# A change to a kernel

A Trainium2 kernel in raw Bass. Each change is traced through the code before it is run; then its result is given, and at the end why.

## The inputs

The reference program's inputs, by name, type and shape:

~~~text
L0_attn_hidden_states: float32 [4, 512, 512]
L0_attn_Wq: float32 [512, 2048]
L0_attn_Wk: float32 [512, 2048]
L0_attn_Wv: float32 [512, 2048]
L0_attn_Wo: float32 [2048, 512]
L0_attn_bo: float32 [512]
L0_ffn_gate_w: float32 [8, 512]
L0_ffn_gate_proj_w: float32 [8, 256, 512]
L0_ffn_up_proj_w: float32 [8, 256, 512]
L0_ffn_down_proj_w: float32 [8, 512, 256]
L0_c: float32 [4, 512]
L0_wmod: float32 [512, 3072]
L1_attn_W_in: float32 [1024, 512]
L1_attn_W_out: float32 [512, 1024]
L1_attn_A_theta: float32 [2, 512, 16]
L1_attn_B_real: float32 [2, 512, 16]
L1_attn_B_imag: float32 [2, 512, 16]
L1_attn_C_real: float32 [2, 512, 16]
L1_attn_C_imag: float32 [2, 512, 16]
L1_attn_norm_w: float32 [512]
L1_ffn_w_gate: float32 [512, 2048]
L1_ffn_w_up: float32 [512, 2048]
L1_ffn_w_down: float32 [2048, 512]
L1_c: float32 [4, 512]
L1_wmod: float32 [512, 3072]
~~~

## The kernel

This version passes the check below. Parts that the changes do not touch are left out, as marked.

~~~python
import math
from contextlib import ExitStack
import concourse.bass as bass
from concourse import mybir
F32 = mybir.dt.float32
F32R = mybir.dt.float32r
BF16 = mybir.dt.bfloat16
I32 = mybir.dt.int32
U32 = mybir.dt.uint32
ALU = mybir.AluOpType
ACT = mybir.ActivationFunctionType
AX_X = mybir.AxisListType.X
P = 128
NB = 4
S = 512
H = 512
NT = S // P
NC = H // P
GA = 8
GE = 8
# ... lines 21 to 28 left out
R_GA0, R_GB0, R_G1, R_R1, R_GB1, R_SB0, R_CB0 = range(7)
N_ROWS = 7
# ... lines 31 to 38 left out
STATS = [(2, 0), (2, 1), (2, 2), (2, 3), ("y", 0), (3, 0), ("y", 1), (3, 1), ("y", 2), (3, 2), ("y", 3), (3, 3)]
# ... lines 40 to 44 left out
MT = P
SLOTS = (2 * NB * S + GE * (MT - 1)) // MT
HS_ROWS = GE * CAP + NB * S
ZERO_ROWS = HS_ROWS // (4 * (GA - 2))
# ... lines 49 to 51 left out
NY = 4
NS = 8
SPARE = NY * P
# ... lines 55 to 121 left out
RING = plan_ring()
# ... lines 123 to 131 left out
    tail = tail_of(stage, g, b)
# ... lines 133 to 157 left out
def build(nc, x_in, wa, wbe, wdn, winout, coef, cT, wmod0, wmod1, gwT, bo, norm_w, out, rows_d_):
    rows_d = nc.dram_tensor("mod_rows_d", (N_ROWS, NB, H), F32, kind="Internal").ap()
    hs_d = nc.dram_tensor("hs_d", (HS_ROWS, HP), F32, kind="Internal").ap()
    u_d = nc.dram_tensor("u_d", (SPARE + NB * S, H), F32, kind="Internal").ap()
    ws_d = nc.dram_tensor("ws_d", (GE, 2, 6, P, 512), F32, kind="Internal").ap()
    with ExitStack() as ctx:
        def sb(name, shape, dt=F32):
            return ctx.enter_context(nc.sbuf_tensor(name, shape, dt))
        def sem(name):
            return ctx.enter_context(nc.semaphore(name))
# ... lines 168 to 170 left out
        row = sb("row", [P, 2, H])
        xnb = sb("xnb", [P, NT * HP])
        xn = xnb[:, 0:NT * H].rearrange("p (t n) -> p t n", t=NT)
        ident = sb("ident", [P, P])
        modc = sb("modc", [P, 4, 2, NC, NB])
        scT = sb("scT", [P, 2, NC, NB])
        cTs = sb("cTs", [P, 2, NC, NB])
        kcoef = sb("kcoef", [P, 8])
        gcol = sb("gcol", [P, NC, NB])
        st6 = sb("st6", [P, NT, 6])
        mv = sb("mv", [P, NT, 2])
        ve = sb("ve", [P, NT])
        tiny = sb("tiny", [P, 1])
        na = sb("na", [P, NT])
# ... lines 185 to 191 stand in the diff
        gwr = sb("gwr", [P, NC, 8])
        m4 = sb("m4", [P, 2, NT])
        mark = sb("mark", [1, len(MOD_PARTS)])
        def shared(makers):
            outs = []
            for maker in makers:
                with ExitStack() as part:
                    outs.append(maker(lambda name, shape, dt=F32: part.enter_context(
                        nc.sbuf_tensor(name, shape, dt))))
            return outs
        def over_hT(a):
            return (a("hg", [P, 3, HP]), a("hts", [P, 2, 2, NC, MT], F32R), a("sgs", [P, 2, 256]),
                    a("pps", [P, 2, 256]), a("at", [P, 2, 2, 2, MT], F32R),
                    a("mst", [P, 8, 1024]), a("tab", [1, 5, TABW], I32), a("sm", [P, NS, 4]))
        (hT, hF, (hg, hts, sgs, pps, at, mst, tab, sm)) = shared(
            [lambda a: a("hT", [P, 2, NC, NB * S], F32R), lambda a: a("hF", [P, NC, NB * S]), over_hT])
        hold1 = sb("hold1", [P, 16384])
        def weights(a):
# ... lines 210 to 215 stand in the diff
            return a("before_x0", [P, 4096]), a("x0", [P, 2, NT, H])
        def over_h1(a):
# ... lines 218 to 225 stand in the diff
        def over_a(a):
            return (a("kt", [P, 2, 2, 256], F32R), a("vt", [P, 2, 2, 2, VW], F32R), a("qt", [P, 2, 2, S], F32R),
                    a("ot", [P, 2, 2, S], F32R), a("kvb", [P, 2, 2, P], F32R), a("rr", [P, 2, S]),
                    a("bor", [P, H]), a("colrow", [NB, H]), a("kvs", [P, 2, VW]))
        def over_ot(a):
            return a("before_num", [P, 5136]), a("num", [P, 2, S])
# ... lines 232 to 245 stand in the diff
        wq = W1b[:, 0:2048].rearrange("p (s c n) -> p s c n", s=2, c=NC)
        wo = W1b[:, 2048:4096].rearrange("p (s c n) -> p s c n", s=2, c=2)
        esp = W2[:, :].rearrange("p (x s n) -> p x s n", x=2, s=2)
# ... lines 249 to 254 stand in the diff
        def scratch(at_, *shape):
            size = math.prod(shape)
            v = stage[:, 1, at_:at_ + size]
# ... lines 258 to 262 left out
        pmask, base, desc = scratch(0, NT + 1, 8), scratch(40, 8), scratch(48, 8)
# ... lines 264 to 285 left out
        bank = [ctx.enter_context(nc.psum_tensor(f"bank{i}", [P, 512], F32)) for i in range(8)]
# ... lines 287 to 309 left out
        row_stored = [sem(f"mod_row_stored{i}") for i in range(N_ROWS)]
# ... lines 311 to 320 left out
        ring_read = sem("ring_read")
        ring_done = sem("ring_done")
# ... lines 323 to 367 left out
        at_lo = sem("b_act_lo")
        dn_full = sem("b_down_full")
        y_evac = sem("b_slot_out_weighted")
# ... lines 371 to 377 stand in the diff
        m_loaded = sem("m_loaded")
        m_scaled = sem("m_scaled")
        m_full = sem("m_full")
# ... lines 381 to 403 left out
        def _(sp):
            sp.dma_start(cTs[:, :, :, :], cT).then_inc(c_loaded, 16)
            def mod_load(i):
                if i > 0:
                    sp.wait_ge(ring_full, RING[("mod", i - 1, "row")] + 1)
                layer, part = MOD_PARTS[i]
                sp.dma_start(mw[:, :], (wmod0, wmod1)[layer][part]).then_inc(mw_loaded, 16)
# ... lines 411 to 414 left out
            def wa_slice(g, j):
                raw(split_a_at(g, j), stage[:, j % 2, :],
                    wa[bass.ds(g, 1), :, j, :].rearrange("a p n -> p (a n)")).then_inc(stage_full[j % 2], 16)
            def we_slice(g, j):
                if j < 3:
                    dst = stage[:, j % 2, :]
                    src = wbe[bass.ds(g - 1, 1), :, j * 1024:(j + 1) * 1024].rearrange("a p n -> p (a n)")
                else:
                    dst = stage[:, 1, :].rearrange("p (e n) -> p e n", e=2)
                    src = wbe[GE - 2:GE, :, bass.ds((g - 1) * 512, 512)].rearrange("e p n -> p e n")
                raw(split_e_at(g, j), dst, src).then_inc(stage_full[j % 2], 16)
            def we_store(g, j):
                x = j % 2
                sp.wait_ge(split_done, split_e_at(g, j) + 1)
                for half in (HI, LO):
# ... lines 430 to 433 left out
                    else:
                        sp.dma_start(ws_d[GE - 2:GE, half, bass.ds(g - 1, 1), :, :].rearrange("e a p n -> p (e a) n"),
                                     esp[:, x, half, :].rearrange("p (e n) -> p e n", e=2).bitcast(F32)) \
                            .then_inc(e_stored[x], 16)
            def zero_rows(g, b):
                sp.wait_ge(zero_ready, 1)
                dst = hs_d[bass.ds(((g - 1) * NB + b) * ZERO_ROWS, ZERO_ROWS), :]
                sp.dma_start(dst.rearrange("(p r) n -> p (r n)", p=P).rearrange("p (k m) -> p k m", k=8),
                             bor[:, 0:ZW].unsqueeze(1).to_broadcast([P, 8, ZW])).then_inc(zero_done, 16)
            def load_x_again(b):
                if b < 2:
                    sp.wait_ge(e_stored[0], 64 * (GA - 2))
                    sp.wait_ge(e_stored[1], 64 * (GA - 2))
                else:
# ... lines 448 to 460 stand in the diff
                    sp.wait_ge(ring_done, RING[("tail", *LAST_A)] + NT)
                elif e == 1:
                    sp.wait_ge(ring_full, RING[("tail", *LAST_A)] + NT)
                    sp.wait_ge(sc_done[1], 16 * 2 * NT)
                    sp.wait_ge(w_all, 16)
                else:
                    end = sp.value_load(tab[0:1, TAB_END, e - 2:e - 1], min_val=1, max_val=SLOTS)
                    sp.wait_ge(w_all, 16 * e)
                    sp.wait_ge(dn_full, end)
                sp.dma_start(WB[:, e % 2, :, :].bitcast(F32).rearrange("p s (c n) -> p (s c) n", n=512),
                             ws_d[e].rearrange("s c p n -> p (s c) n")).then_inc(w_all, 16)
            def mrow_load(b):
                if b == 0:
                    sp.wait_ge(split_done, BASE_D)
                    sp.wait_ge(row_stored[R_CB0], 16)
                    sp.wait_ge(row_stored[R_SB0], 16)
                else:
                    sp.wait_ge(xn_ready, ln_index(1, b - 1) + 1)
                for k, kind in enumerate((R_CB0, R_SB0)):
                    sp.dma_start(mrow[:, k, :], rows_d[kind, b, :].partition_broadcast(P)).then_inc(bmrow_full, 16)
            def wd_slice(g, j):
                raw(split_d_at(g, j), stage[:, j % 2, :],
                    wdn[bass.ds(g, 1), :, j, :].rearrange("a p n -> p (a n)")).then_inc(stage_full[j % 2], 16)
            def pro():
                for part in (SA, CA):
                    sp.dma_start(wm[:, part, :], wmod0[part]).then_inc(wm_loaded[part], 16)
# ... lines 487 to 491 left out
                sp.dma_start(bor[:, :], bo.partition_broadcast(P)).then_inc(bo_loaded, 16)
            def step_a(g, b):
# ... lines 494 to 508 left out
                if last:
                    if b == 0:
                        load_x_again(0)
# ... lines 512 to 527 stand in the diff
                    we_slice(g, 1)
                if b == 1:
                    we_slice(g, 2)
                    we_store(g, 0)
# ... lines 532 to 536 left out
                    wa_slice(g + 1, 1)
                    we_store(g, 3)
                if b == 3:
                    wa_slice(g + 1, 2)
# ... lines 541 to 551 stand in the diff
                load_expert(2)
# ... lines 553 to 558 stand in the diff
                    load_expert(e)
            def back():
# ... lines 561 to 567 stand in the diff
                        crow_load(0)
                wd_slice(0, 2)
                wd_slice(0, 3)
            def crow_load(b):
                if b == 0:
                    sp.wait_ge(row_stored[R_R1], 16)
                else:
                    sp.wait_ge(y_read, NT * b)
                sp.dma_start(crow[:, :], rows_d[R_R1, b, :].partition_broadcast(P)).then_inc(crow_full, 16)
# ... lines 577 to 588 left out
            def store(b):
                sp.wait_ge(ring_done, RING[("tail", "D", GD - 1, b)] + NT)
                sp.dma_start(out[b].rearrange("(t p) n -> p t n", p=P),
                             x[:, b * NT:(b + 1) * NT, :]).then_inc(out_stored, 16)
            def epi():
                store(3)
                sp.wait_ge(out_stored, 16 * NB)
                for stored in row_stored:
                    sp.wait_ge(stored, 16)
            walk(sp, pro, step_a, front, slots, back, step_c, step_d, epi)
        @block.tensor
        def _(pe):
# ... lines 601 to 608 left out
            def ring_slot(n, par):
                if not (isinstance(n, int) and n < 2):
                    pe.wait_ge(ring_read, n - 1)
                return TAIL[par]
            def par_of(stage, g, b, t):
                base = RING[("tail", stage, g if isinstance(g, int) else 1, b)]
# ... lines 615 to 627 left out
            def ln_part(ln, i):
# ... lines 629 to 635 left out
                if t == 0:
                    pe.wait_ge(ring_read, n if k == 2 or b == 0 else n - 1)
# ... lines 638 to 640 left out
            def need_h(k, b):
                pe.wait_ge(ring_done, ln_end(k, b))
# ... lines 643 to 673 left out
            def mod_products(g, b, place):
                for i, use in mod_uses(g, b, place):
# ... lines 676 to 678 left out
                    else:
                        pe.wait_ge(ring_read, RING[("mod", i, "row")] + 1)
# ... lines 681 to 686 left out
            def pro():
# ... lines 688 to 690 left out
                for part in (SA, CA):
                    pe.wait_ge(wm_loaded[part], 16)
                    mod_product(bank[part], wm[:, part, :], 0).then_inc(mrow_full, 1)
# ... lines 694 to 826 left out
            def down(i):
                pe.wait_ge(at_lo, i + 1)
                if i >= 2:
                    pe.wait_ge(y_evac, i - 1)
# ... lines 831 to 847 left out
            def back():
                pe.wait_ge(m_scaled, 8)
                for half, banks in ((0, (0, 1)), (1, (4, 5))):
                    if half == 0:
                        pe.wait_ge(s_p, SLOTS)
# ... lines 853 to 860 left out
            def step_c(b):
                if b == 0:
                    pe.wait_ge(m_lo, 4)
                    pe.wait_ge(y_evac, SLOTS)
                pe.wait_ge(dg_lo, NC * (b + 1))
                for t in range(NT):
# ... lines 867 to 870 left out
                    if n < 2:
                        pe.wait_ge(ring_read, ln_at(2, 0, 2 + n) + 1)
                    else:
                        pe.wait_ge(res_read, n - 1)
                    for c in range(NC):
                        if t == 0:
                            pe.wait_ge(ring_done, ln_at(2, b, c) + 1)
# ... lines 878 to 928 left out
        def _(act):
            def load_row(stage_, g, b):
                kind = {"A": R_GA0, "D": R_GB1}[stage_]
                if b == 0 and isinstance(g, int) and g == (GA - 1 if stage_ == "A" else 0):
                    act.wait_ge(row_stored[kind], 16)
                if stage_ == "A":
# ... lines 935 to 941 stand in the diff
                    act.wait_ge(ring_read, RING[("tail", stage_, g - 1, b + 2)] + NT)
                else:
                    act.wait_ge(ring_read, g * (NB * NT) + (RING[("tail", stage_, 1, b + 2)] - 2 * NB * NT + NT))
                act.dma_start(row[:, b % 2, :], rows_d[kind, b, :].partition_broadcast(P)) \
                    .then_inc(row_full[b % 2], 16)
            def wsplit(count, j, dst):
                act.wait_ge(stage_full[j % 2], count)
                act.activation(dst, stage[:, j % 2, :], ACT.Copy).then_inc(split_hi, 1)
            def split_a(g, j):
                dst = (W1a[:, 0:1024], W1a[:, 1024:2048], W1b[:, 0:1024], W1b[:, 2048:3072])[j]
                if isinstance(g, int) and g == 0:
                    wsplit(16 * (j // 2 + 1), j, dst)
# ... lines 954 to 957 left out
            def split_d(g, j):
                w = (W1a, W1a, W1b, W1b)[j] if j < 4 else None
                dst = w[:, (j % 2) * 2048:(j % 2) * 2048 + 1024] if j < 4 else \
                    W2[:, (j - 4) * 1024:(j - 3) * 1024]
                wsplit(g * 48 + (8 * BASE_D + 16 * (j // 2 + 1)), j, dst)
            def ln_out(ln, half):
# ... lines 964 to 969 left out
                elif k == 1:
                    act.wait_ge(ring_done, RING[("mod", 8, "col")] + 1)
                if n0 > 0:
                    act.wait_ge(ring_read, n0)
                for i in range(2):
                    ln_out_chunk(ln, 2 * half + i)
            def ln_out_chunk(ln, c):
# ... lines 977 to 979 left out
                if n >= 2:
                    act.wait_ge(ring_done, n - 1)
                if k == 1:
                    act.activation(hF[:, c, b * S:(b + 1) * S], TAIL[n % 2][:, :], ACT.Copy) \
                        .then_inc(ring_read, 1)
                    return
                act.activation(tmp[:, n % 2, :], ln_bank(n)[:, :], ACT.Identity,
                               scale=modc[:, k, 1, c, b:b + 1], bias=modc[:, k, 0, c, b:b + 1]) \
                    .then_inc(ring_read, 1)
                act.wait_ge(ring_read, n + 1)
# ... lines 990 to 1010 left out
            def out_hi(s, pair):
                act.wait_ge(o_num, s * 2 + (pair - 1))
                act.activation(ot[:, HI, pair, :], num[:, pair, :], ACT.Copy).then_inc(o_hi, 1)
            def num_out(s, pair):
# ... lines 1015 to 1019 left out
                act.activation(num[HD:P, pair, :], low[HD:P, :], ACT.Copy).then_inc(n_out, 1)
            def step_a(g, b):
# ... lines 1022 to 1048 left out
                if b == 1 and not (first or last):
                    for stored in row_stored:
                        act.wait_ge(stored, 16)
# ... lines 1052 to 1058 left out
                for pair in range(2):
# ... lines 1060 to 1062 left out
                    act.activation(qt[:, HI, pair, :], bank[pair][:, :], ACT.Relu).then_inc(pj_hi, 1)
                    if pair == 0:
# ... lines 1065 to 1067 left out
                        for i in range(2):
                            act.activation(kvs[:, i, :], KV[i][:, VW:2 * VW], ACT.Copy).then_inc(kv_part, 1)
# ... lines 1070 to 1178 left out
            def step_c(b):
                for t in range(NT):
# ... lines 1181 to 1185 left out
                    act.activation(sqj[:, :], bank[YB[n % 5]][:, :], ACT.Square,
                                   accum_out=csum[:, n:n + 1]).then_inc(y_sq, 1)
# ... lines 1188 to 1195 left out
            def step_d(g, b):
# ... lines 1197 to 1207 left out
                for r in range(4):
# ... lines 1209 to 1219 left out
                    act.activation(hh[:, r, :], bank[r % 2][:, :], ACT.Silu).then_inc(d_silu, 1)
# ... lines 1221 to 1250 left out
        def _(dve):
# ... lines 1252 to 1255 left out
            def seq(ins, which):
                chain[which] += 1
                link(ins, {"ln": ln_chain, "p": pchain, "rt": rt_chain}[which], chain[which])
            def take(n, par, after_act=False):
                if after_act:
                    dve.wait_ge(ring_read, n)
                dve.wait_ge(ring_full, n + 1)
                if not (isinstance(n, int) and n < 2):
                    dve.wait_ge(ring_done, n - 1)
# ... lines 1265 to 1268 left out
                    seq(dve.tensor_tensor(na[:, :], ve[:, :], rstd[:, :], ALU.mult), "ln")
# ... lines 1270 to 1273 left out
            def ln_stats(k, b, tiles):
                if 0 in tiles:
                    if k == 0:
                        dve.wait_ge(x_in_s[b], 16)
                    else:
                        dve.wait_ge(ring_done, RING[("tail", "A", GA - 1, b)] + NT)
# ... lines 1280 to 1286 left out
                seq(dve.tensor_scalar(ve[:, :], mv[:, :, 1], EPS, None, ALU.add), "ln")
# ... lines 1288 to 1299 left out
            def apply_rows(b):
                dve.wait_ge(bmrow_full, 32 * (b + 1))
                if b == 1:
                    dve.wait_ge(e_stored[0], 64 * (GA - 2))
                    dve.wait_ge(e_stored[1], 64 * (GA - 2))
# ... lines 1305 to 1312 stand in the diff
                for t in range(NT):
                    chain["ln"] += 1
                    dve.wait_ge(ln_chain, chain["ln"])
# ... lines 1316 to 1318 left out
            def routing_constants():
                dve.wait_ge(split_done, BASE_D)
                seq(dve.memset(pmask[:, NT, :], 0.0), "rt")
                seq(dve.tensor_scalar(base, iota8[:, :], float(CAP), None, ALU.mult), "rt")
# ... lines 1323 to 1335 left out
            def logits(b):
                n = RING[("rt", b)]
                dve.wait_ge(ring_read, n)
                dve.wait_ge(ring_full, n + 1)
                dve.tensor_copy(lg[:, :, :], TAIL[n % 2][:, 0:NT * 8].rearrange("p (t e) -> p t e", t=NT)) \
                    .then_inc(ring_read, 1)
                dve.wait_ge(ring_read, n + 1)
# ... lines 1343 to 1367 left out
            def positions(b):
                n = RING[("pf", b)]
                dve.wait_ge(ring_read, n)
# ... lines 1371 to 1373 left out
                dve.tensor_tensor(base, base, TAIL[n % 2][:, NT * 8:(NT + 1) * 8], ALU.add).then_inc(ring_read, 1)
# ... lines 1375 to 1380 left out
            def slot_table():
# ... lines 1382 to 1384 left out
                dve.wait_ge(ring_read, RING[("pf", NB - 1)] + 1)
# ... lines 1386 to 1408 left out
            def pro():
# ... lines 1410 to 1413 left out
                dve.memset(vt[:, :, LO, :, P:VW].bitcast(F32), 0.0).then_inc(aconst, 1)
# ... lines 1415 to 1417 left out
                for part in (SA, CA):
                    dve.wait_ge(mrow_full, part + 1)
                    dve.tensor_copy(prow[:, part, :], bank[part][0:NB, :]).then_inc(mrow_copied, 1)
# ... lines 1421 to 1427 left out
                for c in range(NC):
                    dve.wait_ge(h_hi, c + 1)
                    dve.tensor_tensor(hT[:, LO, c, 0:S], tmp[:, c % 2, :], hT[:, HI, c, 0:S].bitcast(F32),
                                      ALU.subtract).then_inc(ring_done, 1)
# ... lines 1432 to 1464 left out
            def tail_evac(stage_, g, b, t):
# ... lines 1466 to 1473 left out
                xt = x[:, tb * NT + t, :]
# ... lines 1475 to 1494 left out
                else:
                    dve.tensor_tensor(tmp[:, par, :], TAIL[par][:, :], row[:, tb % 2, :], ALU.mult) \
                        .then_inc(ring_read, 1)
            def invert(s, pair, halves=(0, 1)):
                dve.wait_ge(n_out, s * 2 + (pair - 1))
                for half in halves:
                    h = slice(half * 256, (half + 1) * 256)
                    dve.reciprocal(rr[:, pair, h], rr[:, pair, h]).then_inc(r_rec, 1)
# ... lines 1503 to 1506 left out
            def sum_states(s):
                for pair in range(2):
                    dve.wait_ge(kv_part, s * 2 + (pair + 1))
                    dve.tensor_tensor(kvs[:, pair, :], KV[pair][:, 0:VW], kvs[:, pair, :], ALU.add).then_inc(kv_sum, 1)
# ... lines 1511 to 1514 left out
            def step_a(g, b):
# ... lines 1516 to 1519 left out
                for t in range(NT):
# ... lines 1521 to 1523 left out
                    dve.tensor_tensor(vt[:, t % 2, LO, :, 0:P],
                                      bank[t % 2][:, 256:512].rearrange("p (a n) -> p a n", a=2),
                                      vt[:, t % 2, HI, :, 0:P].bitcast(F32), ALU.subtract).then_inc(pj_lo, 1)
# ... lines 1527 to 1574 left out
                if first and b == 3:
                    tuple_coefficients()
                    dve.wait_ge(acc_begun, 1)
                    dve.memset(bor[:, :], 0.0).then_inc(zero_ready, 1)
# ... lines 1579 to 1602 left out
            def slots():
# ... lines 1604 to 1607 left out
                def product(i):
# ... lines 1609 to 1611 left out
                    dve.tensor_tensor(pps[:, i % 2, :].rearrange("p (k n) -> p k n", k=2),
                                      sgs[:, i % 2, :].rearrange("p (k n) -> p k n", k=2),
                                      bank[i % 2][:, :].rearrange("p (k u n) -> p k u n", k=2, u=2)[:, :, 1, :],
                                      ALU.mult).then_inc(s_p, 1)
                def act_lo(i):
                    dve.wait_ge(at_hi, i + 1)
                    dve.tensor_tensor(at[:, i % 2, LO, :, :], bank[5][:, 0:2 * MT].rearrange("p (k n) -> p k n", k=2),
                                      at[:, i % 2, HI, :, :].bitcast(F32), ALU.subtract).then_inc(at_lo, 1)
                def tokens(i):
                    dve.wait_ge(hg_full[i % 3], 16 * (i // 3 + 1))
# ... lines 1622 to 1636 stand in the diff
                    if i >= 1:
                        act_lo(i - 1)
                    if i + 1 < SLOTS:
                        rows_lo(i + 1)
# ... lines 1641 to 1644 left out
                act_lo(SLOTS - 1)
                weighted(SLOTS - 1)
            def diagonals():
                for b in range(NB):
                    for c in range(NC):
                        dve.wait_ge(dg_hi, b * NC + c + 1)
# ... lines 1651 to 1659 stand in the diff
                col = column((k, b))
                for t in range(NT):
                    last = dve.bn_stats(st6[:, t, :], x[:, b * NT + t, :])
                seq(last, "ln")
                for t in range(NT):
                    last = dve.bn_aggr(cmv[:, col + t, :], st6[:, t, :])
                seq(last, "ln")
            def c_scales(*whats):
# ... lines 1668 to 1672 left out
                    seq(dve.tensor_scalar(cve[:, lo:mid], cmv[:, lo:mid, 1], EPS, None, ALU.add), "ln")
# ... lines 1674 to 1678 left out
                seq(dve.tensor_scalar(r.bitcast(I32), v.bitcast(I32), -0.5, MAGIC, ALU.mult, ALU.add), "ln")
                for _ in range(3):
                    seq(dve.tensor_tensor(a_, v, r, ALU.mult), "ln")
                    seq(dve.scalar_tensor_tensor(out=a_, in0=a_, scalar=-0.5, in1=r, op0=ALU.mult, op1=ALU.mult), "ln")
                    seq(dve.scalar_tensor_tensor(out=r, in0=a_, scalar=1.5, in1=r, op0=ALU.add, op1=ALU.mult), "ln")
                if lns:
                    dve.scalar_tensor_tensor(out=cnm[:, lo:mid], in0=cmv[:, lo:mid, 0], scalar=-1.0, in1=crs[:, lo:mid],
                                             op0=ALU.mult, op1=ALU.mult).then_inc(c_scaled, len(lns))
            def matrix_lo(half):
                for j in range(2):
                    m = 2 * half + j
                    dve.wait_ge(m_hi, m + 1)
                    dve.tensor_tensor(M[:, LO, m, :], bank[((0, 1), (4, 5))[half][j]][:, :], M[:, HI, m, :].bitcast(F32),
# ... lines 1692 to 1703 stand in the diff
                dve.tensor_tensor(x[:, n, :], TAIL[t % 2][:, :], x[:, n, :], ALU.add).then_inc(res_read, 1)
            def normed(b, tiles):
                dve.wait_ge(crow_full, 16 * (b + 1))
                col = column(("y", b))
                for t in tiles:
                    n = NT * b + t
                    dve.scalar_tensor_tensor(out=yn[:, t, :], in0=bank[YB[n % 5]][:, :],
                                             scalar=crs[:, col + t:col + t + 1], in1=crow[:, :], op0=ALU.mult,
                                             op1=ALU.mult).then_inc(y_read, 1)
            def add_normed(b, t):
                n = NT * b + t
                dve.wait_ge(y_read, n + 1)
                dve.tensor_tensor(x[:, n, :], x[:, n, :], yn[:, t, :], ALU.add).then_inc(c_add, 1)
# ... lines 1717 to 1736 left out
            def step_d(g, b):
# ... lines 1738 to 1742 left out
                for r in range(4):
                    dve.wait_ge(du_full, s * 4 + (r + 1))
                    dve.wait_ge(d_silu, s * 4 + (r + 1))
                    dve.tensor_tensor(hh[:, r, :], hh[:, r, :], bank[4 + r % 2][:, :], ALU.mult).then_inc(d_h, 1)
# ... lines 1747 to 1801 left out
        def _(pool):
# ... lines 1803 to 1823 left out
            def passed(n):
                pool.wait_ge(ring_done, n)
                pool.wait_ge(ring_read, n + 1)
                pool.memset(mark[:, 0:1], 0.0).then_inc(ring_done, 1)
            def ln_out(ln, half):
# ... lines 1829 to 1831 left out
                for i in range(2):
# ... lines 1833 to 1838 left out
                    lo_part(hT[:, LO, c, hs], tmp[:, n % 2, :], hT[:, HI, c, hs]).then_inc(ring_done, 1)
            def add_tail(tail, n0):
                ts, tg, tb = tail
                key = RING[("tail", ts, tg if isinstance(tg, int) else 1, tb)]
                for t in range(NT):
                    if ts == "A" and not (isinstance(tg, int) and tg == GA - 1):
                        pool.wait_ge(ring_done, n0 + t)
                        pool.wait_ge(ring_read, n0 + (t + 1))
                        pool.tensor_tensor(mark[:, 2:3], mark[:, 0:1], mark[:, 1:2], ALU.add).then_inc(ring_done, 1)
                        continue
                    pool.wait_ge(ring_read, n0 + t + 1)
                    xt = x[:, tb * NT + t, :]
                    if ts == "A":
                        pool.wait_ge(x0_loaded[X0_AT[tb]], X0_COUNT[tb])
                        pool.tensor_tensor(xt, x0[:, X0_AT[tb], t, :], tmp[:, (key + t) % 2, :], ALU.add) \
                            .then_inc(ring_done, 1)
                        continue
                    pool.tensor_tensor(xt, xt, tmp[:, (key + t) % 2, :], ALU.add).then_inc(ring_done, 1)
# ... lines 1857 to 1860 left out
            def pro():
                pool.memset(ident[:, :], 0.0).then_inc(zeroed, 1)
                pool.wait_ge(zeroed, 1)
                pool.affine_select(out=ident[:, :], in_=ident[:, :], compare_op=ALU.not_equal, fill=1.0, base=0,
# ... lines 1865 to 1875 stand in the diff
                chained(pool.memset(ones[:, :], 1.0))
                pool.wait_ge(gw_loaded, 16)
                pool.affine_select(out=upper[:, :], in_=ones[:, :], compare_op=ALU.is_gt, fill=0.0, base=0,
                                   pattern=[[1, P]], channel_multiplier=-1).then_inc(routing_consts, 1)
# ... lines 1880 to 1884 left out
            def gate(v):
                sign = prow[:, SIGN, :]
# ... lines 1887 to 1891 left out
            def mod_out(g, b, place):
                for i, use in mod_uses(g, b, place):
                    n = RING[("mod", i, use)]
                    layer, part = MOD_PARTS[i]
                    pool.wait_ge(ring_read, n + 1)
                    if use == "col":
                        k, sc = 2 * layer + COL_KIND[layer, part] // 2, COL_KIND[layer, part] % 2
                        pool.tensor_scalar(modc[:, k, sc, :, :],
                                           tmp[:, n % 2, 0:16].rearrange("p (c b) -> p c b", c=NC),
                                           float(sc), None, ALU.add).then_inc(ring_done, 1)
                    else:
                        pool.memset(mark[:, i:i + 1], 0.0).then_inc(ring_done, 1)
            def mod_rows(g, b):
                for i in MOD_FINISH[b]:
                    kind, v = ROW_KIND[MOD_PARTS[i]], mod_row[i]
                    pool.wait_ge(ring_done, RING[("mod", i, "col" if MOD_PARTS[i] in COL_KIND else "row")] + 1)
                    if kind == R_GB1:
                        pool.wait_ge(row_stored[R_R1], 16)
# ... lines 1910 to 1913 left out
                    if kind == R_R1:
                        pool.dma_start(rows_d[R_G1], v).then_inc(row_stored[R_G1], 16)
                        v = prow[:, SIGN, :]
                        pool.dma_start(v, norm_w.partition_broadcast(NB)).then_inc(nw_loaded, 16)
                        pool.wait_ge(nw_loaded, 16)
                        chained(pool.tensor_tensor(v, v, prow[:, GATE1, :], ALU.mult))
                    pool.dma_start(rows_d[kind], v).then_inc(row_stored[kind], 16)
            def scatter(b):
# ... lines 1922 to 1926 left out
                for t in range(NT):
                    for k in range(2):
                        n = b * NT + t
                        pool.indirect_dma_start(out=places[:, :],
                                                out_offset=bass.IndirectOffsetOnAxis(ap=pos[:, k, n:n + 1], axis=0),
                                                in_=hb[b][:, t, k:k + HP - 1], in_offset=None).then_inc(sc_done[b], 16)
# ... lines 1933 to 1965 left out
            def front():
# ... lines 1967 to 1975 left out
                ln_out((1, 3), 1)
                passed(RING[("pf", 2)])
                scatter(2)
# ... lines 1979 to 1993 stand in the diff
                    for j in range(max(0, i - NY + 1), i):
                        pool.wait_ge(us_done[j % NY], added(j) if j < NY else first + (added(j) - 16))
# ... lines 1996 to 2018 stand in the diff
                ln_out((2, 0), 1)
            def add_normed(b, t):
                n = NT * b + t
                pool.wait_ge(y_read, n + 1)
                pool.tensor_tensor(x[:, n, :], x[:, n, :], yn[:, t, :], ALU.add).then_inc(p_add, 1)
            def ln_chunk(ln, c):
# ... lines 2025 to 2027 left out
                hs = slice(b * S, (b + 1) * S)
                lo_part(hT[:, LO, c, hs], tmp[:, n % 2, :], hT[:, HI, c, hs]).then_inc(ring_done, 1)
# ... lines 2030 to 2069 left out
def kernel(**inputs):
# ... lines 2071 to 2106 left out
    rows_d = nc.dram_tensor("rows_d", (6, NB, H), F32, kind="Internal").ap()
# ... lines 2108 to 2110 left out
~~~

## The check

Each version is built for the chip and then run in the instruction-level simulator with its race detector on. The run must end, and the outputs must be finite and agree with the reference within bounds. A version can fail by a data race, a semaphore race, a deadlock, NaN or inf, wrong values, a read of memory that it has not written, or a refusal by the build. The simulator fills memory that was never written with NaN and refuses most reads of bytes that still belong to an earlier tile. The race detector takes semaphore waits and drains, with what follows from them, as order. Queue order serves between TensorE's matmuls and transposes, except in the row-tile case below; on another engine it does not order a compute instruction's write after an earlier compute instruction's read, whatever the distance. It also counts as data races, when nothing orders them, two engines on one PSUM bank and 32-partition quadrant, reads included; two matmuls from different row tiles of one tiling mode into one bank and quadrant; and two Pool instructions in which different Q7 cores both read or both write the same 16 partitions, the cores being counted from each operand's start partition. A wait on an engine's compute instruction covers its earlier compute instructions. Most reads of SBUF or PSUM bytes last written under another tensor's name are refused, padding included.

## Change 1, to the kernel above

~~~diff
--- before.py
+++ after.py
@@ -185,7 +185,7 @@
         rstd = sb("rstd", [P, NT])
         ssum = sb("ssum", [P, NT])
         pos = sb("pos", [P, 2, NB * NT], I32)
-        idc = sb("idc", [P, NB * NT + NY, 2], I32)
+        idc = sb("idc", [P, NB * NT + NY], I32)
         upper = sb("upper", [P, P])
         ones = sb("ones", [P, P])
         iota8 = sb("iota8", [P, 8])
@@ -210,6 +210,8 @@
             return a("W1a", [P, 4096], F32R), a("W2", [P, 4096], F32R), a("w2_pad", [P, 16]), a("W1b", [P, 4096], F32R)
         def over_w2(a):
             return a("before_xw", [P, 4096]), a("xw", [P, NT, H])
+        def over_u(a):
+            return a("before_u", [P, 6144]), a("u0", [P, NT, H])
         def over_mods(a):
             return a("before_mw", [P, 4096]), a("mw", [P, NC * H]), a("prow", [NB, 4, H])
         def over_x0(a):
@@ -218,8 +220,8 @@
             return a("before_h1", [P, 6144]), a("h1", [P, NT, HP])
         def over_diag(a):
             return a("before_dg", [P, 8208]), a("dg", [P, NB, 2, NC, P], F32R)
-        ((W1a, W2, _, W1b), WB, (_, xw), (_, mw, prow), (_, x0), (_, h1), (_, dg)) = shared(
-            [weights, lambda a: a("WB", [P, 2, 2, 3072], F32R), over_w2, over_mods, over_x0, over_h1, over_diag])
+        ((W1a, W2, _, W1b), WB, (_, xw), (_, u0), (_, mw, prow), (_, x0), (_, h1), (_, dg)) = shared(
+            [weights, lambda a: a("WB", [P, 2, 2, 3072], F32R), over_w2, over_u, over_mods, over_x0, over_h1, over_diag])
         hold2 = sb("hold2", [P, 12304])
         def over_pro(a):
             return a("before_wm", [P, 2064]), a("wm", [P, 2, NC * H])
@@ -232,14 +234,14 @@
         def over_front(a):
             return a("h2", [P, 2, NT, HP])
         def over_slots(a):
-            return a("before_yt", [P, 4128]), a("yt", [P, NY, H]), a("gbt", [P, NY, H])
+            return a("before_yt", [P, 4128]), a("yt", [P, NY, H])
         def over_c(a):
             return (a("M_", [P, 4096], F32R), a("crow", [P, H]), a("sqj", [P, S], BF16), a("yn", [P, NT, S]),
-                    a("between_cmv", [P, 8224 - 4096 - 512 - 256 - 2048]), a("cmv", [P, len(STATS) * NT, 2]),
+                    a("grow", [P, 2, H]), a("between_cmv", [P, 8224 - 4096 - 512 - 256 - 2048 - 1024]), a("cmv", [P, len(STATS) * NT, 2]),
                     a("cst", [P, 4, len(STATS) * NT]), a("csum", [P, NB * NT]))
         def over_d(a):
             return (a("hh", [P, 4, S]), a("mx", [P, S]), a("fl", [P, 6, S], BF16), a("ad", [P, 4, 2, S], F32R))
-        ((_, wm), (kt, vt, qt, ot, kvb, rr, bor, colrow, kvs), (_, num), h2, (_, yt, gbt), (M_, crow, sqj, yn, _, cmv, cst, csum),
+        ((_, wm), (kt, vt, qt, ot, kvb, rr, bor, colrow, kvs), (_, num), h2, (_, yt), (M_, crow, sqj, yn, grow, _, cmv, cst, csum),
          (hh, mx, fl, ad)) = shared([over_pro, over_a, over_ot, over_front, over_slots, over_c, over_d])
         hold3 = sb("hold3", [P, 9232])
         wkv = W1a[:, :].rearrange("p (s c n) -> p s c n", s=2, c=NC)
@@ -249,6 +251,8 @@
         M = M_[:, :].rearrange("p (s c n) -> p s c n", s=2, c=NC)
         gud = [w[:, :].rearrange("p (r s u c n) -> p r s u c n", r=2, s=2, u=2, c=NC) for w in (W1a, W1b)]
         wdd = W2[:, :].rearrange("p (s r n) -> p s r n", s=2, r=4)
+        ub = [u0, yn]
+        gate_row = [grow[:, 0, :], grow[:, 1, :], row[:, 0, :], row[:, 1, :]]
         cve, crs, cna, cnm = (cst[:, i, :] for i in range(4))
         hb = [xnb[:, :].rearrange("p (t n) -> p t n", t=NT), h1[:, :, :], h2[:, 0, :, :], h2[:, 1, :, :]]
         mrow = stage[:, 0, :].rearrange("p (k n) -> p k n", k=2)
@@ -371,7 +375,9 @@
         id_ready = sem("token_numbers_ready")
         ud_stored = sem("b_sum_begun")
         sm_done = sem("b_slot_tokens_copied")
-        gb_full = [sem(f"b_slot_gates_gathered{i}") for i in range(NY)]
+        grow_full = sem("b_gate_rows_loaded")
+        u_dve = sem("b_sum_added_by_vector")
+        u_pool = sem("b_sum_added_by_pool")
         us_done = [sem(f"b_slot_out_added{i}") for i in range(NY)]
         turn = sem("b_slot_turn")
         x_back = [sem(f"b_x_loaded{b}") for b in range(NB)]
@@ -448,13 +454,16 @@
                     sp.wait_ge(ring_done, RING[("tail", "A", GA - 1, {2: 0, 3: 2}[b])] + NT)
                 sp.dma_start(x0[:, X0_AT[b], :, :], x_in[b].rearrange("(t p) n -> p t n", p=P)) \
                     .then_inc(x0_loaded[X0_AT[b]], 16)
-            def begin_sum(b):
-                if b == 0:
-                    sp.dma_start(u_d[0:SPARE, :].rearrange("(k p) n -> p k n", p=P),
-                                 bor[:, :].unsqueeze(1).to_broadcast([P, NY, H])).then_inc(ud_stored, 16)
-                sp.wait_ge(ring_done, RING[("tail", "A", GA - 1, b)] + NT)
-                sp.dma_start(u_d[SPARE + b * S:SPARE + (b + 1) * S, :].rearrange("(t p) n -> p t n", p=P),
-                             x[:, b * NT:(b + 1) * NT, :]).then_inc(ud_stored, 16)
+            def begin_sum(i):
+                rows = SPARE if i == NB else S
+                dst = u_d[SPARE + i * S:SPARE + (i + 1) * S, :] if i < NB else u_d[0:SPARE, :]
+                sp.dma_start(dst.rearrange("(k p) n -> p k n", p=P),
+                             bor[:, :].unsqueeze(1).to_broadcast([P, rows // P, H])).then_inc(ud_stored, 16)
+            def gate_rows():
+                sp.wait_ge(row_stored[R_GB0], 16)
+                sp.wait_ge(ring_read, RING[("tail", "A", GA - 1, 3)] + NT)
+                for b in range(NB):
+                    sp.dma_start(gate_row[b], rows_d[R_GB0, b, :].partition_broadcast(P)).then_inc(grow_full, 16)
             def load_expert(e):
                 if e == 0:
                     sp.wait_ge(pj_full, 6 * NB * GA)
@@ -512,16 +521,16 @@
                         load_x_again(1)
                     if b == 1:
                         mrow_load(0)
+                        for i in range(NB + 1):
+                            begin_sum(i)
                         sp.wait_ge(row_stored[R_G1], 16)
                         for b_ in range(NB):
                             sp.dma_start(gcol[:, :, b_], rows_d[R_G1, b_, :].rearrange("(c p) -> p c", p=P),
                                          allow_slow_non_contiguous=True).then_inc(gcol_full, 16)
                     if b == 2:
                         load_x_again(2)
-                        begin_sum(0)
                     if b == 3:
                         mrow_load(1)
-                        begin_sum(1)
                     return
                 if b == 0:
                     we_slice(g, 0)
@@ -541,11 +550,9 @@
                 zero_rows(g, b)
             def front():
                 load_x_again(3)
-                begin_sum(2)
                 mrow_load(2)
                 mrow_load(3)
                 load_expert(0)
-                begin_sum(3)
                 load_expert(1)
             def slots():
                 sp.wait_ge(tab_ready, 1)
@@ -553,6 +560,7 @@
                 for i in range(8):
                     sp.dma_start(mst[:, i, :], winout[i]).then_inc(m_loaded, 16)
                 load_expert(3)
+                gate_rows()
                 wd_slice(0, 0)
                 wd_slice(0, 1)
                 for e in range(4, GE):
@@ -561,7 +569,10 @@
                 for i in range(SLOTS - NY, SLOTS):
                     sp.wait_ge(us_done[i % NY], added(i))
                 for b in range(NB):
-                    sp.dma_start(x[:, b * NT:(b + 1) * NT, :],
+                    if b >= 2:
+                        sp.wait_ge(u_dve, 2 * (b - 1))
+                        sp.wait_ge(u_pool, 2 * (b - 1))
+                    sp.dma_start(ub[b % 2][:, :, :],
                                  u_d[SPARE + b * S:SPARE + (b + 1) * S, :].rearrange("(t p) n -> p t n", p=P)) \
                         .then_inc(x_back[b], 16)
                     if b == 0:
@@ -935,7 +946,8 @@
                     if b >= 2:
                         act.wait_ge(ring_read, RING[("tail", "A", GA - 1, b - 2)] + NT)
                 elif isinstance(g, int) and g == 0 and b < 2:
-                    act.wait_ge(ring_read, RING[("tail", "A", GA - 1, b + 2)] + NT)
+                    act.wait_ge(u_dve, 2 * NB)
+                    act.wait_ge(u_pool, 2 * NB)
                 elif b >= 2:
                     act.wait_ge(ring_read, ring_at(stage_, g, b - 2) + NT)
                 elif isinstance(g, int):
@@ -1305,8 +1317,8 @@
                 if b >= 2:
                     dve.wait_ge(nn_full, 2 * NB * GA)
                 if b == 0:
-                    dve.wait_ge(id_ready, 4)
-                dve.tensor_copy(hb[b][:, :, 1:3].bitcast(I32), idc[:, b * NT:(b + 1) * NT, :])
+                    dve.wait_ge(id_ready, 2)
+                dve.tensor_copy(hb[b][:, :, 1:2].bitcast(I32), idc[:, b * NT:(b + 1) * NT].unsqueeze(2))
                 for t in range(NT):
                     dve.scalar_tensor_tensor(out=xn_of(1, b)[:, t, :], in0=x[:, b * NT + t, :], scalar=mv[:, t, 0:1],
                                              in1=mrow[:, 0, :], op0=ALU.subtract, op1=ALU.mult).then_inc(ln_chain, 1)
@@ -1622,15 +1634,14 @@
                     if i >= NS:
                         dve.wait_ge(us_done[i % NY], added(i - NS))
                     dve.tensor_tensor(sm[:, i % NS, 0:1], hg[:, i % 3, 0:1], hg[:, i % 3, HP - 1:HP], ALU.add)
-                    dve.tensor_tensor(sm[:, i % NS, 1:3].bitcast(I32), hg[:, i % 3, 1:3].bitcast(I32),
-                                      idc[:, NB * NT + i % NY, :], ALU.max).then_inc(sm_done, 1)
+                    dve.tensor_tensor(sm[:, i % NS, 1:2].bitcast(I32), hg[:, i % 3, 1:2].bitcast(I32),
+                                      idc[:, NB * NT + i % NY:NB * NT + i % NY + 1], ALU.max).then_inc(sm_done, 1)
                 def weighted(i):
                     dve.wait_ge(dn_full, i + 1)
-                    dve.wait_ge(gb_full[i % NY], 16 * (i // NY + 1))
                     if i >= NY:
                         dve.wait_ge(us_done[i % NY], added(i - NY))
-                    dve.scalar_tensor_tensor(out=yt[:, i % NY, :], in0=bank[6 + i % 2][:, :], scalar=sm[:, i % NS, 0:1],
-                                             in1=gbt[:, i % NY, :], op0=ALU.mult, op1=ALU.mult).then_inc(y_evac, 1)
+                    dve.tensor_scalar(yt[:, i % NY, :], bank[6 + i % 2][:, :], sm[:, i % NS, 0:1], None,
+                                      ALU.mult).then_inc(y_evac, 1)
                 rows_lo(0)
                 tokens(0)
                 for i in range(SLOTS):
@@ -1651,9 +1662,18 @@
                         dve.scalar_tensor_tensor(out=dg[:, b, LO, c, :], in0=ident[:, :], scalar=gcol[:, c, b:b + 1],
                                                  in1=dg[:, b, HI, c, :].bitcast(F32), op0=ALU.mult,
                                                  op1=ALU.subtract).then_inc(dg_lo, 1)
+            def add_sum(b):
+                dve.wait_ge(x_back[b], 16)
+                dve.wait_ge(grow_full, 16 * NB)
+                for t in range(2):
+                    seq(dve.tensor_tensor(ub[b % 2][:, t, :], ub[b % 2][:, t, :], gate_row[b], ALU.mult), "ln")
+                for t in range(2):
+                    xt = x[:, b * NT + t, :]
+                    dve.tensor_tensor(xt, xt, ub[b % 2][:, t, :], ALU.add).then_inc(u_dve, 1)
             def c_stats(k, b):
                 if k == 2:
-                    dve.wait_ge(x_back[b], 16)
+                    dve.wait_ge(u_dve, 2 * (b + 1))
+                    dve.wait_ge(u_pool, 2 * (b + 1))
                 else:
                     dve.wait_ge(c_add, 2 * (b + 1))
                     dve.wait_ge(p_add, 2 * (b + 1))
@@ -1692,12 +1712,16 @@
                                       ALU.subtract).then_inc(m_lo, 1)
             def back():
                 diagonals()
+                add_sum(0)
                 c_stats(2, 0)
                 c_scales((2, 0))
                 matrix_lo(0)
+                add_sum(1)
                 c_stats(2, 1)
                 c_scales((2, 1))
+                add_sum(2)
                 matrix_lo(1)
+                add_sum(3)
             def gated(b, t):
                 n = NT * b + t
                 dve.wait_ge(res_full, n + 1)
@@ -1865,11 +1889,8 @@
                                    pattern=[[-1, P]], channel_multiplier=1).then_inc(const_ready, 1)
                 pool.dma_start(gwr[:, :, :], gwT).then_inc(gw_loaded, 16)
                 last = NB * NT
-                pool.iota(idc[:, 0:last, 0], pattern=[[P, last]], base=SPARE, channel_multiplier=1).then_inc(id_ready, 1)
-                pool.iota(idc[:, 0:last, 1], pattern=[[1, NB], [0, NT]], base=R_GB0 * NB, channel_multiplier=0) \
-                    .then_inc(id_ready, 1)
-                pool.iota(idc[:, last:last + NY, 0], pattern=[[P, NY]], base=0, channel_multiplier=1).then_inc(id_ready, 1)
-                pool.iota(idc[:, last:last + NY, 1], pattern=[[0, NY]], base=0, channel_multiplier=0).then_inc(id_ready, 1)
+                pool.iota(idc[:, 0:last], pattern=[[P, last]], base=SPARE, channel_multiplier=1).then_inc(id_ready, 1)
+                pool.iota(idc[:, last:last + NY], pattern=[[P, NY]], base=0, channel_multiplier=1).then_inc(id_ready, 1)
                 split_a(0, 2)
                 split_a(0, 3)
                 chained(pool.memset(mark[:, :], 0.0))
@@ -1979,15 +2000,8 @@
                 passed(RING[("rt", 3)])
                 passed(RING[("pf", 3)])
                 scatter(3)
+            turns = [0]
             def slots():
-                gates = rows_d.rearrange("k b n -> (k b) n")
-                def gather_gates(i):
-                    pool.wait_ge(sm_done, i + 1)
-                    if i >= NY:
-                        pool.wait_ge(y_evac, i - NY + 1)
-                    pool.indirect_dma_start(out=gbt[:, i % NY, :], out_offset=None, in_=gates[:, :],
-                                            in_offset=bass.IndirectOffsetOnAxis(
-                                                ap=sm[:, i % NS, 2:3].bitcast(I32), axis=0)).then_inc(gb_full[i % NY], 16)
                 def add_out(i):
                     if i > NY:
                         first = pool.value_load(tab[0:1, TAB_FIRST, i:i + 1], min_val=0, max_val=16)
@@ -1996,23 +2010,29 @@
                         turns[0] += 1
                         pool.tensor_tensor(mark[:, 3:4], mark[:, 1:2], mark[:, 2:3], ALU.add).then_inc(turn, 1)
                         pool.wait_ge(turn, turns[0])
+                    pool.wait_ge(sm_done, i + 1)
                     pool.wait_ge(y_evac, i + 1)
                     pool.indirect_dma_start(out=u_d[:, :],
                                             out_offset=bass.IndirectOffsetOnAxis(
                                                 ap=sm[:, i % NS, 1:2].bitcast(I32), axis=0),
                                             in_=yt[:, i % NY, :], in_offset=None,
                                             compute_op=ALU.add).then_inc(us_done[i % NY], 16)
-                turns = [0]
-                for stored in (row_stored[R_GA0], row_stored[R_GB0]):
-                    pool.wait_ge(stored, 16)
                 pool.wait_ge(ud_stored, 16 * (NB + 1))
-                gather_gates(0)
-                gather_gates(1)
                 for i in range(SLOTS):
-                    if i + 2 < SLOTS:
-                        gather_gates(i + 2)
                     add_out(i)
+            def add_sum(b):
+                pool.wait_ge(x_back[b], 16)
+                pool.wait_ge(grow_full, 16 * NB)
+                for t in range(2, NT):
+                    turns[0] += 1
+                    ut = ub[b % 2][:, t, :]
+                    pool.tensor_tensor(ut, ut, gate_row[b], ALU.mult).then_inc(turn, 1)
+                    pool.wait_ge(turn, turns[0])
+                    xt = x[:, b * NT + t, :]
+                    pool.tensor_tensor(xt, xt, ut, ALU.add).then_inc(u_pool, 1)
             def back():
+                for b in range(NB):
+                    add_sum(b)
                 split_d(0, 0)
                 split_d(0, 1)
                 ln_out((2, 0), 0)
~~~

### Trace

1. The hunks in order.
- `idc` goes from [P, 20, 2] to [P, 20].
- New `u0` at column 6144 of the weights region; `gbt` is dropped; new `grow` [P,2,H] in the stage C region.
- `ub = [u0, yn]`; `gate_row` takes both halves of `grow` and both halves of `row`.
- `gb_full` is replaced by `grow_full`, `u_dve`, `u_pool`.
- `begin_sum` now stores zeros from `bor`, five calls at b == 1 of the last A step. `gate_rows` is added. `back` reloads into `ub` instead of `x`.
- The ACT `load_row` wait changes.
- `id_ready` goes from 4 to 2; the id copy narrows from `hb[b][:, :, 1:3]` to `1:2`.
- `tokens` and `weighted` narrow; `add_sum` appears on DVE and Pool; the iotas narrow; `gather_gates` is removed.

2. Layout sums. `between_cmv` = 8224 − 4096 − 512 − 256 − 2048 − 1024 = 288, positive, so `cmv` stays at 8224. `u0` ends at 6144 + 2048 = 8192, below `dg` at 8208. `dg` starting at 8208 equals 6144 + 4·HP, the end of `h1`, with HP = 516. `before_yt` 4128 = 2·4·516, the end of `h2`. So HP = 516 by two printed constants. `yt` ends at 6176, and `grow` occupies 6912 to 7935. No clash inside stage C.

3. Who reads the narrowed id columns? A routed row has 516 words. `sm[..0:1]` sums `hg[..0:1]` and `hg[..HP-1:HP]`, so word 0 and word 515 are the two weights. Before the change, words 1 and 2 held the token number and the gate row number, and both were consumed: `sm[:, i % NS, 2:3]` was the gather index. That leaves words 3 to 514, exactly 512 words, for `xn_of(1, b)`, which is written by `dve.scalar_tensor_tensor(out=xn_of(1, b)[:, t, :], ...)` after the copy. Had that output included word 2, the earlier gate numbers would have been destroyed. So 1 + 2 + 512 + 1 = 516 with no slack.

4. Who writes word 2 now? The only printed writer was `dve.tensor_copy(hb[b][:, :, 1:3].bitcast(I32), ...)`. It is now `hb[b][:, :, 1:2]`. HP and `xn_of` are untouched by the diff, so nothing moved left to fill the hole. The lines of `xn_of` and of the weight writes are left out; the passing layout fixes them as in step 3.

5. Who reads word 2? The unchanged scatter: `in_=hb[b][:, t, k:k + HP - 1]`. For k = 0 it covers words 0 to 514; for k = 1, words 1 to 515. Both include word 2, for every t from 0 to 3 and every b.

6. Trips by b. For b = 0, `hb[0]` is `xnb`; word 2 of tile t is at t·516 + 2 = 2, 518, 1034, 1550, all inside `xnb[:, 0:NT * H]`, 2048 words, which is the `xn` view of the same tensor used by the stage A layer norms. Those bytes hold finite old values under the name `xnb`, so that read passes. For b = 1, `hb[1]` is `h1[:, :, :]`, a tenant of the region shared with `W1a`, `W2`, `W1b`, starting at 6144. Words 6146, 6662, 7178 and 7694 fall in the `W2` span, 4096 to 8191, last written as `W2` or a sharing tenant. Under the name `h1` nobody writes them. For b = 2 and 3, `hb` is `h2`, over stage A's `kt`, `vt` and others, with the same hole. So `scatter(1)`, in which each DMA copies bytes belonging to another tensor, is refused under the check, padding included.

7. Could an earlier memset of `h1` or `h2` cover it? None is printed, and the passing version had no need of one, since its words 0 to 515 were all written. Nothing added by the diff writes `h1` or `h2`.

8. The id values themselves: two iotas each increment `id_ready`, and the wait is 2. `base=SPARE` and base 0 match the u_d rows. `max` of an id with a spare number stays elementwise on [P,1]. Closed.

9. Zero source: `bor` is zeroed with `zero_ready` in the first A step; SP waits `zero_ready` in `zero_rows` before the last step's `begin_sum`. Five stores give 80, and Pool waits `16 * (NB + 1)` = 80. Closed. `grow` may overlap `bor`; VW is left out. SP itself does not wait on `ud_stored` before `gate_rows`, but `load_expert(3)` waits `dn_full` at an expert's end; if that end passes slot 5, `down` needs `y_evac`, `weighted(4)` needs `us_done`, and that follows `ud_stored`. This is only a possible weakness, later than step 6.

10. `gate_row[2]` and `[3]` reuse `row`: SP waits `ring_read` at the last A tail plus NT, and its readers `tail_evac` count there. Refill for D waits `u_dve` and `u_pool` at 8, the last adds. `ub` reuse: the load of b = 2 waits 2 and 2, b = 3 waits 4 and 4. Closed.

11. Same-engine pairs: DVE multiplies go through `seq`, which counts on `ln_chain`; the Pool multiply waits `turn`. `c_stats(2, b)` waits both engines' counts 2(b + 1). `weighted` reads one PSUM tensor with a [P,1] scalar, legal for VectorE. The Trainium skill's PSUM page allows VectorE reads of any dtype there.

12. Weighing. The hole at word 2 is met on every schedule, first at `scatter(1)` in `front`, before any of the slot or back changes run. The `bor`/`grow` order is only possible and comes later. The forecast is a refused read of bytes that still belong to another tile.

Verdict before the run: it reads memory that it has not written, or goes out of bounds (chance of passing: 8 in 100).

### Result

The version read memory that it had not written, or went out of bounds.

~~~text
RuntimeError: Attempt to read data for sbuf tensor h1 (id: 58) accessed memory that's potentially conflicting with
  - x0 (line 199, 
~~~

## Trying a fix

Step 6 found it: `h1` in the message is `hb[1]`, whose word 2 lost its writer when the id copy narrowed to `1:2`. The cut message names `x0`, last tenant of columns 4096 to 8191. `scatter` still sends word 2, so the copy must fill it for every b.

~~~diff
--- before.py
+++ after.py
@@ -461,4 +461,5 @@
                              bor[:, :].unsqueeze(1).to_broadcast([P, rows // P, H])).then_inc(ud_stored, 16)
             def gate_rows():
+                sp.wait_ge(ud_stored, 16 * (NB + 1))
                 sp.wait_ge(row_stored[R_GB0], 16)
                 sp.wait_ge(ring_read, RING[("tail", "A", GA - 1, 3)] + NT)
@@ -1319,5 +1320,6 @@
                 if b == 0:
                     dve.wait_ge(id_ready, 2)
-                dve.tensor_copy(hb[b][:, :, 1:2].bitcast(I32), idc[:, b * NT:(b + 1) * NT].unsqueeze(2))
+                dve.tensor_copy(hb[b][:, :, 1:3].bitcast(I32),
+                                idc[:, b * NT:(b + 1) * NT].unsqueeze(2).to_broadcast([P, NT, 2]))
                 for t in range(NT):
                     dve.scalar_tensor_tensor(out=xn_of(1, b)[:, t, :], in0=x[:, b * NT + t, :], scalar=mv[:, t, 0:1],
~~~

Each token number now fills words 1 and 2; word 2 is moved but no longer used, and the wait on `id_ready` covers the source. The added wait for 80 on `ud_stored` answers step 9's doubt, and its five stores are issued earlier on SP. The remaining risk is a later fault, hidden so far, over `u0`, `yn` or `grow`, whose neighbours are partly left out. Chance of passing: 82 in 100.

The patched version passed the check.

The run confirms that filling word 2 removes the refused read; nothing was run on a chip. The patch cures that read, though no printed line uses the word's value, so a copy is kept for padding. "must fill it for every b" is too strong: by step 6, `xnb` passes at b = 0. "last tenant" is a guess, as `x0` heads a list. The `ud_stored` wait, for step 9's doubt, was not tested alone and is not proven necessary.

## Why change 1 failed

The deciding rule is the check's: most reads of bytes last written under another tensor's name are refused, padding included, whether or not a later instruction uses their value. Before the change, the copy to words 1 and 2 wrote the gate row number under the name of `hb[b]`, so the whole-row scatter met no stale word. The refusal is the simulator's; on a chip the stale word seems harmless, since `tokens` no longer reads word 2 and it lies outside the 512 words of `xn_of`.

The trace in hindsight. The forecast was right. Steps 4 to 6 decided it and hold. The message gives `x0` as a conflicting tenant, which step 6 covered only as "a sharing tenant"; it names no instruction, so the scatter of b = 1 is the likely reader. Step 7's last sentence is too wide: the narrowed copy that the diff adds does write word 1 of `h1` and `h2`, though not word 2. Step 3 rested on the left-out lines of `xn_of` and the weight writes; step 12's place for `scatter(1)` in `front` is also on left-out lines. Step 9's doubt about `grow` over `bor` is met in the patched version by the wait on `ud_stored` in `gate_rows`; no run shown here reached a verdict on that order without it.

To carry over. When a change narrows the write of a packed row's fields but keeps the row width, list every word that later whole-row copies read and find its writer under that tensor's name.
